# A change to a kernel

A Trainium2 kernel in Tile for eight cores. Each change is traced through the code before it is run; then its result is given, and at the end why.

## The inputs

From the reference program:

~~~python
kernel_name = 'mk_decoder_postln_d1_seqx_r8_6158b8'
~~~

The reference program's inputs, by name, type and shape, before any split over the cores:

~~~text
x: bfloat16 [32, 64, 128]
ctx_1024: bfloat16 [32, 64, 128]
L0_attn_in_proj_w: bfloat16 [384, 128]
L0_attn_in_proj_b: bfloat16 [384]
L0_attn_out_proj_w: bfloat16 [128, 128]
L0_attn_out_proj_b: bfloat16 [128]
L0_xattn_Wq: bfloat16 [128, 128]
L0_xattn_bq: bfloat16 [128]
L0_xattn_Wk: bfloat16 [128, 128]
L0_xattn_bk: bfloat16 [128]
L0_xattn_Wv: bfloat16 [128, 128]
L0_xattn_bv: bfloat16 [128]
L0_xattn_Wo: bfloat16 [128, 128]
L0_xattn_bo: bfloat16 [128]
L0_ffn_sW1: bfloat16 [1, 128, 512]
L0_ffn_sb1: bfloat16 [1, 512]
L0_ffn_sW2: bfloat16 [1, 512, 128]
L0_ffn_sb2: bfloat16 [1, 128]
L0_ffn_rW1: bfloat16 [15, 128, 256]
L0_ffn_rb1: bfloat16 [15, 256]
L0_ffn_rW2: bfloat16 [15, 256, 128]
L0_ffn_rb2: bfloat16 [15, 128]
L0_ffn_gW: bfloat16 [128, 15]
L0_ffn_gb: bfloat16 [15]
~~~

## The kernel

This version passes the check below.

~~~python
from concourse import mybir
import numpy as np
import ml_dtypes
AF = mybir.ActivationFunctionType
ALU = mybir.AluOpType
AX = mybir.AxisListType
BF = mybir.dt.bfloat16
F32 = mybir.dt.float32
EPS = 1e-5
def input_shard_spec():
    ax = ("core_a", "core_b", "hbm")
    return {"x": (None, ax, None), "ctx_1024": (ax, None, None)}
def _consts():
    p = np.arange(128)
    ident = np.eye(128)
    maskq = ((p[:, None] % 32) // 8 == np.arange(4)[None, :]).astype(np.float64)
    sel = np.zeros((128, 8, 32))
    for g in range(4):
        for b in range(8):
            sel[32 * g + b, b, :] = -1.0
    res = np.eye(128)
    res[0:127, 127] = -1.0
    res[127, :] = 0.0
    parts = [maskq, -ident, sel.reshape(128, 256), res, 2.0 * res]
    return np.concatenate(parts, axis=1).astype(ml_dtypes.bfloat16)
def kernel(tc, ins, outs):
    with tc.manual_schedule():
        _body(tc, ins, outs)
def _body(tc, ins, outs):
    nc = tc.nc
    out = outs[0]
    V, A, G, SP = nc.vector, nc.scalar, nc.gpsimd, nc.sync
    def mm(o, l, r, start=True, stop=True, tp=None):
        return nc.tensor.matmul(o, lhsT=l, rhs=r, start=start, stop=stop, skip_group_check=True, tile_position=tp)
    T = nc.tensor.transpose
    cd = nc.inline_tensor(_consts(), name="kconsts")
    with tc.sbuf_pool(name="sb", bufs=1) as pool, tc.psum_pool(name="ps", bufs=1) as pp:
        def sb(name, shape, dt=BF):
            return pool.tile(shape, dt, name=name)
        def ps(name, shape, bank, dt=F32):
            return pp.tile(shape, dt, name=name, offset=2048 * bank)
        xs = [sb(f"xs{t}", [128, 128]) for t in range(2)]
        xv = ins["x"].rearrange("s (t b) e -> t b s e", t=2)
        ct = sb("ct", [128, 644])
        ws = sb("ws", [128, 2, 128])
        wv = sb("wv", [128, 128])
        bz = sb("bz", [128, 640])
        cs = sb("cs", [128, 2, 128])
        wos = sb("wos", [128, 128])
        wx = sb("wx", [128, 2, 128])
        NW = 512 + 3840
        W = sb("W", [128, NW + 144])
        Wb = sb("Wb", [128, NW + 144])
        bxt = sb("bxt", [128, 4, 32])
        wop = sb("wop", [128, 2, 8, 128])
        vxb = sb("vxb", [128, 2, 16, 2, 32])
        res = sb("res", [128, 2, 128])
        rb2 = sb("rb2", [128, 128])
        gbf = sb("gbf", [128, 2, 128])
        w2s = sb("w2s", [128, 4, 128])
        w2r = sb("w2r", [128, 15, 2, 128])
        G.dma_start(out=xs[1][:], in_=xv[1])
        V.memset(bz[:].bitcast(F32), 0.0)
        ident = sb("ident", [128, 128])[:]
        G.memset(ident, 0.0)
        G.affine_select(out=ident, in_=ident, compare_op=ALU.not_equal, fill=1.0, base=0, pattern=[[-1, 128]],
                        channel_multiplier=1)
        wsv = ins["L0_attn_in_proj_w"].rearrange("(k p) i -> p k i", p=128)
        SP.dma_start(out=ws[:, 0:2], in_=wsv[:, 0:2])
        SP.dma_start(out=xs[0][:], in_=xv[0])
        SP.dma_start(out=bz[0:1, 0:384], in_=ins["L0_attn_in_proj_b"][:].unsqueeze(0))
        SP.dma_start(out=ct[:], in_=cd[:, 0:644])
        A.preload_act_table_set("natural_log_exp_and_others")
        SP.dma_start(out=wv[:], in_=wsv[:, 2])
        SP.dma_start(out=cs[:], in_=ins["ctx_1024"].rearrange("n t e -> (n t) e").rearrange("(t p) e -> p t e", p=128))
        SP.dma_start(out=wos[:], in_=ins["L0_attn_out_proj_w"][:, :])
        for i, k in ((1, "v"), (0, "k")):
            SP.dma_start(out=wx[:, i, :], in_=ins["L0_xattn_W" + k][:, :])
        SP.dma_start(out=W[0:127, NW + 16:NW + 144], in_=ins["L0_xattn_Wq"][0:127, :])
        SP.dma_start(out=Wb[0:127, NW + 16:NW + 144], in_=ins["L0_xattn_Wq"][127:128, :].to_broadcast([127, 128]))
        SP.dma_start(out=W[0:127, 0:512], in_=ins["L0_ffn_sW1"][0, 0:127, :])
        SP.dma_start(out=Wb[0:127, 0:512], in_=ins["L0_ffn_sW1"][0, 127:128, :].to_broadcast([127, 512]))
        def load_w(e0, e1):
            n = e1 - e0
            SP.dma_start(out=W[0:127, 512 + 256 * e0:512 + 256 * e1].rearrange("d (e f) -> d e f", e=n),
                         in_=ins["L0_ffn_rW1"][e0:e1, 0:127, :].rearrange("e d f -> d e f"))
        def load_wb(e0, e1):
            n = e1 - e0
            SP.dma_start(out=Wb[0:127, 512 + 256 * e0:512 + 256 * e1].rearrange("d (e f) -> d e f", e=n),
                         in_=ins["L0_ffn_rW1"][e0:e1, 127:128, :].rearrange("e d f -> d e f").to_broadcast([127, n, 256]))
        load_w(0, 7)
        load_wb(0, 7)
        load_w(7, 15)
        SP.dma_start(out=W[0:127, NW:NW + 15], in_=ins["L0_ffn_gW"][0:127, :])
        SP.dma_start(out=Wb[0:127, NW:NW + 15], in_=ins["L0_ffn_gW"][127:128, :].to_broadcast([127, 15]))
        ones = sb("ones", [128, 256])
        V.memset(ones[:], 1.0)
        V.memset(bxt[:].rearrange("p j d -> p (j d)").bitcast(F32), 0.0)
        epst = sb("epst", [128, 1], F32)
        V.memset(epst[:], EPS)
        mhalf = sb("mhalf", [128, 1], F32)
        V.memset(mhalf[:], -0.5)
        nm = sb("nm", [128, 4, 32])
        V.memset(nm[:], 0.0)
        vXf = sb("vX", [128, 1152])
        vX = vXf[:].rearrange("p (a q h b c) -> p a q h b c", a=2, q=4, h=4, b=4)
        V.memset(vXf[:].bitcast(F32), 0.0)
        yc1 = sb("yc1", [128, 2, 128])
        dr1 = [sb(f"dr1{t}", [128, 128]) for t in range(2)]
        x1s = sb("x1s", [128, 256])
        V.memset(x1s[96:128, :], 1.0)
        x2T = [sb(f"x2T{p}", [128, 128]) for p in range(2)]
        for p in range(2):
            V.memset(x2T[p][96:128, :], 1.0)
        G.dma_start(out=bz[0:1, 512:640], in_=ins["L0_xattn_bv"][:].unsqueeze(0))
        G.dma_start(out=bxt[0:16, :, 0:8], in_=ins["L0_xattn_bk"].rearrange("(c d) -> c d", d=8).unsqueeze(1).to_broadcast([16, 4, 8]))
        G.dma_start(out=bz[0:1, 384:512], in_=ins["L0_attn_out_proj_b"][:].unsqueeze(0))
        G.dma_start(out=W[127:128, NW + 16:NW + 144], in_=ins["L0_xattn_bq"][:].unsqueeze(0))
        G.dma_start(out=Wb[127:128, NW + 16:NW + 144], in_=cd[127:128, 388:516])
        wqp = sb("wqp", [128, 16, 32])
        G.memset(wqp[:].rearrange("p c d -> p (c d)").bitcast(F32), 0.0)
        for b4 in range(4):
            V.memset(vX[32 * b4:32 * b4 + 32, :, :, :, b4, 8:9].rearrange("p a q h c -> p (a q h) c"), 1.0)
        def late_loads():
            G.memset(rb2[:].bitcast(F32), 0.0)
            G.memset(gbf[:].rearrange("p a e -> p (a e)").bitcast(F32), 0.0)
            G.dma_start(out=res[0:127], in_=cd[0:127, 388:644].rearrange("p (a c) -> p a c", a=2))
            G.dma_start(out=res[127:128, 0, :], in_=ins["L0_xattn_bo"][:].unsqueeze(0))
            G.dma_start(out=res[127:128, 1, :], in_=ins["L0_ffn_sb2"][:, :])
            G.memset(wop[:].rearrange("p n c d -> p (n c d)").bitcast(F32), 0.0)
            wo2 = ins["L0_xattn_Wo"].rearrange("(g c d) e -> g d c e", g=2, c=8)
            for g in range(2):
                for n2 in range(2):
                    r = 64 * g + 32 * n2
                    G.dma_start(out=wop[r:r + 8, n2, :, :], in_=wo2[g])
        def late_loads2():
            G.dma_start(out=W[127:128, NW:NW + 15], in_=ins["L0_ffn_gb"][:].unsqueeze(0))
            G.dma_start(out=W[127:128, 0:512], in_=ins["L0_ffn_sb1"][:, :])
            G.dma_start(out=W[127:128, 512:NW], in_=ins["L0_ffn_rb1"].rearrange("e f -> (e f)").unsqueeze(0))
            G.dma_start(out=rb2[0:15], in_=ins["L0_ffn_rb2"][:, :])
        late_loads()
        def warm(cols, bank):
            wt = ps(f"warm{len(warms)}", [128, 512], bank)
            warms.append(wt)
            for c in range(cols, 0, -512):
                c = min(c, 512)
                mm(wt[:, 0:c], ident, ct[:, 0:c])
        warms = []
        def fold(a, b, eng=V):
            eng.tensor_tensor(W[0:127, a:b], W[0:127, a:b], Wb[0:127, a:b], ALU.subtract)
        maskq = ct[:, 0:4]
        negi = ct[:, 4:132]
        sel = ct[:, 132:388]
        xT = sb("xT", [128, 256])
        pwT = ps("pwT", [128, 2, 128], 5, BF)
        for k in range(2):
            T(pwT[:, k, :], ws[:, k, :], ident)
        for t in (0, 1):
            pxT = ps(f"pxT{t}", [128, 128], 4 if t == 0 else 2, BF)
            T(pxT[:], xs[t][:], ident)
            V.tensor_copy(xT[:, 128 * t:128 * t + 128], pxT[:])
        pQ = [ps(f"pQ{k}", [128, 256], 6 - 3 * k) for k in range(2)]
        maskf = sb("maskf", [128, 4], F32)
        V.tensor_copy(maskf[:], maskq)
        wT = sb("wT", [128, 3, 128])
        A.copy(wT[:, 0:2], pwT[:])
        pK = ps("pK", [128, 256], 7)
        pV = ps("pV", [128, 2, 128], 4)
        for t_ in pQ:
            mm(t_[:], bz[:, 0:128], ones[:], stop=False)
        for t_, c in ((pQ[1], 0), (pQ[0], 0), (pK, 1)):
            mm(t_[:], wT[:, c, :], xT[:], start=(c == 1))
        pwV = ps("pwV", [128, 128], 5, BF)
        T(pwV[:], wv[:], ident)
        kT = sb("kT", [128, 8, 32])
        qbd = sb("qbd", [128, 8, 4, 32])
        pQv = [t_[:].rearrange("p (b s) -> p b s", b=8) for t_ in pQ]
        qv = V.tensor_tensor(qbd[:, :, 0:2].rearrange("p b h s -> p h b s"),
                             pQv[0].unsqueeze(1).to_broadcast([128, 2, 8, 32]),
                             maskq[:, 0:2].unsqueeze(2).unsqueeze(3).to_broadcast([128, 2, 8, 32]), ALU.mult)
        for h in (2, 3):
            qa = A.activation(qbd[:, :, h], pQv[1], AF.Copy, scale=maskf[:, h:h + 1])
            tc.declare_no_dep(qa.ins, qv.ins, reason="disjoint heads")
        A.copy(kT[:].rearrange("p b s -> p (b s)"), pK[:])
        V.tensor_copy(wT[:, 2], pwV[:])
        V.memset(vxb[:, 0].rearrange("p h n d -> p (h n d)"), 0.0)
        S1a = ps("S1a", [128, 4, 512], 0)
        for hq in range(4):
            r = slice(32 * hq, 32 * hq + 32)
            for b in range(8):
                mm(S1a[:, hq, 32 * b:32 * b + 32], qbd[r, b].rearrange("p h s -> p (h s)"), kT[r, b, :], tp=(32 * hq, 0))
        for bh in range(2):
            mm(pV[:, bh, :], ones[:, 0:128], bz[:, 256:384], start=(bh == 0), stop=False)
            mm(pV[:, bh, :], xT[:, 128 * bh:128 * bh + 128], wT[:, 2, :], start=False)
        cT = sb("cT", [128, 256])
        nmT = sb("nmT", [128, 128])
        wop_perm = sb("wosp", [128, 4, 4, 8])
        pT = sb("pT", [128, 4, 256])
        V.tensor_copy(wop_perm[:], wos[:].rearrange("o (hq h d) -> o h hq d", hq=4, h=4))
        S1c = ps("S1c", [128, 2, 512], 5)
        S1b = [S1c[:, :, 0:256], S1a[:, 0:2, 256:512]]
        pnT = [ps("pnT0", [128, 128], 7, BF)[:], S1a[:, 2, 256:320].bitcast(BF)]
        red = []
        def s1b(a):
            for k in range(2):
                r = slice(64 * a + 32 * k, 64 * a + 32 * k + 32)
                for bh in range(2):
                    for b4 in range(4):
                        b = 4 * bh + b4
                        m_ = mm(S1b[a][32 * b4:32 * b4 + 32, k, 128 * bh:128 * bh + 128], kT[r, b, :],
                                qbd[r, b].rearrange("p h s -> p (h s)"), start=(bh == 0), stop=False, tp=(64 * a + 32 * k, 32 * b4))
                        if a:
                            tc.declare_no_dep(m_.ins, red[1].ins, reason="other banks")
        def shift1(a):
            for k in range(2):
                r = slice(64 * a + 32 * k, 64 * a + 32 * k + 32)
                for bh in range(2):
                    mm(S1b[a][:, k, 128 * bh:128 * bh + 128], sel[r, 128 * bh:128 * bh + 128], nmT[r, :],
                       start=False, tp=(64 * a + 32 * k, 0))
        def exp1(a):
            A.activation(pT[:, 2 * a:2 * a + 2, :], S1b[a], AF.Exp, scale=8.0 ** -0.5)
        def vx_copy(b4, eng):
            r = slice(32 * b4, 32 * b4 + 32)
            eng(vX[r, :, :, :, b4, 0:8].rearrange("p a q h d -> p (a q h) d"), pV[r].rearrange("p a (g d) -> p (a g) d", d=8))
        for a in range(2):
            red.append(V.tensor_reduce(nm[:, 2 * a:2 * a + 2, 0:8],
                            S1a[:, 2 * a:2 * a + 2, 0:256].rearrange("p q (b k) -> p q b k", k=32), AX.X, ALU.max))
        s1b(0)
        vx_copy(0, A.copy)
        T(pnT[0][0:64, :], nm[:, 0:2].rearrange("p q b -> p (q b)"), ident)
        A.copy(nmT[0:64, :], pnT[0][0:64, :])
        s1b(1)
        vx_copy(1, A.copy)
        T(pnT[1], nm[:].rearrange("p q b -> p (q b)"), ident)
        shift1(0)
        exp1(0)
        V.tensor_copy(nmT[64:128, :], pnT[1][64:128, :])
        shift1(1)
        vx_copy(2, V.tensor_copy)
        vx_copy(3, V.tensor_copy)
        exp1(1)
        pcT = ps("pcT", [128, 256], 7, BF)
        for t in range(2):
            T(pcT[:, 128 * t:128 * t + 128], cs[:, t, :], ident)
        V.tensor_copy(cT[:].rearrange("e (n r h) -> e n r h", n=4, r=4), pcT[:].rearrange("e (n h r) -> e n r h", n=4, r=4))
        poW = ps("poW", [128, 128], 4, BF)
        T(poW[:], wop_perm[:].rearrange("o h q d -> o (h q d)"), ident)
        owT = sb("owT", [128, 128])
        V.tensor_copy(owT[:], poW[:])
        A1 = ps("A1", [128, 2, 4, 4, 9], 5)
        pKx = ps("pKx", [128, 16, 64], 6)
        def kbias(k):
            mm(pKx[:, 8 * k:8 * k + 8, :], bxt[:].rearrange("c j d -> c (j d)"),
               ident[:, 8 * k:8 * k + 8].unsqueeze(2).to_broadcast([128, 8, 64]), stop=False)
        pVr = ps("pVr", [128, 2, 128], 4)
        for a in range(2):
            for hq in (2 * a, 2 * a + 1):
                for bh in range(2):
                    for h in range(4):
                        mm(A1[32 * h:32 * h + 32, bh, hq], pT[:, hq, 128 * bh + 32 * h:128 * bh + 32 * h + 32],
                           vX[:, bh, hq, h], tp=(0, 32 * h))
        for p in range(2):
            mm(pVr[:, p, :], cT[:, 128 * p:128 * p + 128], wx[:, 1, :], start=(p == 0), stop=False)
            mm(pVr[:, p, :], ones[:, 0:128], bz[:, 512:640], start=False)
        vr = sb("vr", [128, 2, 128])
        A.copy(vr[:], pVr[:])
        vd = nc.dram_tensor("vscratch", [2, 2, 16, 4, 128], BF)
        for p in range(2):
            for n2 in range(2):
                SP.dma_start(out=vd[p, n2].rearrange("c r (h d) -> (r h) c d", d=8),
                             in_=vr[64 * n2:64 * n2 + 64, p].rearrange("t (c d) -> t c d", d=8))
        vc = sb("vc", [128, 2, 128])
        for n2 in range(2):
            SP.dma_start(out=vc[64 * n2:64 * n2 + 64], in_=vd[:, n2].rearrange("p c r f -> (c r) p f"))
        load_wb(7, 15)
        SP.dma_start(out=w2s[:], in_=ins["L0_ffn_sW2"][0].rearrange("(p k) d -> p k d", k=4))
        for e in range(0, 15, 3):
            SP.dma_start(out=w2r[:, e:e + 3], in_=ins["L0_ffn_rW2"][e:e + 3].rearrange("e (p j) d -> p e j d", j=2))
        pY = [ps(f"pY{t}", [128, 128], t) for t in range(2)]
        for t in range(2):
            mm(pY[t][:], xT[:, 128 * t:128 * t + 128], ident, stop=False)
            mm(pY[t][:], ones[:, 0:128], bz[:, 384:512], start=False, stop=False)
        kbias(0)
        rc = sb("rc", [128, 2, 4, 4], F32)
        V.reciprocal(rc[:], A1[:, :, :, :, 8])
        om = sb("om", [128, 2, 4, 4, 8])
        oT = sb("oT", [128, 2, 128])
        for t in range(2):
            V.tensor_tensor(om[:, t].rearrange("p b q d -> p q b d"), A1[:, t, :, :, 0:8],
                            rc[:, t].unsqueeze(3).to_broadcast([128, 4, 4, 8]), ALU.mult)
        for t in range(2):
            V.transpose(oT[:, t, :], om[:, t].rearrange("p b q d -> p (b q d)"))
            mm(pY[t][:], oT[:, t, :], owT[:], start=False)
        def heads8(pt, wsrc, src, m=8, cr=range(16)):
            for c in cr:
                for j in range(4):
                    mm(pt[32 * j:32 * j + m, c, :], wsrc[:, m * c:m * c + m], src(j),
                       start=(m == 32 and c % 8 == 0), tp=(0, 32 * j))
        cTv = cT[:].rearrange("e (n r hh j) -> e n hh j r", n=4, hh=4, j=4)
        csrc = lambda j: cTv[:, :, :, j, :]
        kbias(1)
        heads8(pKx, wx[:, 0], csrc)
        warm(512, 4)
        st = sb("l1s", [128, 2, 6], F32)
        mv = sb("l1m", [128, 2, 2], F32)
        rs = sb("l1r", [128, 2], F32)
        for t in range(2):
            V.bn_stats(st[:, t, :], pY[t][:])
        for t in range(2):
            V.bn_aggr(mv[:, t, :], st[:, t, :])
        A.activation(rs[:], mv[:, :, 1], AF.Ln, bias=epst[:])
        A.activation(rs[:], rs[:], AF.Exp, scale=-0.5)
        x1sv = x1s[:].rearrange("e (s b) -> e b s", b=8)
        px1 = [ps(f"px1{t}", [128, 128], 2 + t) for t in range(2)]
        for t in range(2):
            V.tensor_scalar(yc1[:, t, :], pY[t][:], mv[:, t, 0:1], None, ALU.subtract)
        V.tensor_scalar(dr1[0][:], ident, rs[:, 0:1], None, ALU.mult)
        V.tensor_scalar(dr1[1][:], ident, rs[:, 1:2], None, ALU.mult)
        V.tensor_tensor(wqp[:, :, 0:8], W[:, NW + 16:NW + 144].rearrange("e (c d) -> e c d", d=8),
                        Wb[:, NW + 16:NW + 144].rearrange("e (c d) -> e c d", d=8), ALU.subtract)
        for t in range(2):
            mm(px1[t][:], yc1[:, t, :], dr1[t][:])
            cp = A.copy if t == 0 else V.tensor_copy
            cp(x1sv[0:127, 4 * t:4 * t + 4, :], px1[t][0:127].rearrange("e (b s) -> e b s", b=4))
        x1r = sb("x1r", [128, 8, 32])
        with tc.collective(replica_groups=[list(range(8))], shared_outs=[x1r[:]], sems=1) as cc:
            cc.remote_dma_broadcast_einops(x1r[:], x1s[:], remote_sem=cc.sems[0], rearrange="R p (S c) -> S p R c")
            cc.wait_inc(cc.sems[0], 16, acquire=[x1r[:]])
        warm(1536, 4)
        def pm(t):
            return t.rearrange("p c (g r) -> p c g r", r=4)
        kx = sb("kx", [128, 16, 16, 4])
        qx = sb("qx", [128, 16, 16, 4])
        A.copy(kx[:].rearrange("p g c r -> p c g r"), pm(pKx[:]))
        V.memset(vxb[:, 1].rearrange("p h n d -> p (h n d)"), 0.0)
        fold(0, 2304)
        x1tok = sb("x1tok", [128, 4, 8, 8])
        G.tensor_copy(x1tok[:], x1r[:].rearrange("e R (n b) -> e n R b", n=4))
        for n2 in range(2):
            r = slice(64 * n2, 64 * n2 + 64)
            G.tensor_copy(vxb[r, :, :, n2, 0:8], vc[r].rearrange("q p (h d) -> q p h d", d=8))
        late_loads2()
        x1v = x1r[:].rearrange("e (hh jl) (n jh r) -> e hh jl n jh r", jl=2, n=4, jh=2)
        pQx = ps("pQx", [128, 16, 64], 4)
        heads8(pQx, wqp[:].rearrange("e c d -> e (c d)"),
               lambda j: x1v[:, :, j // 2, :, j % 2, :].rearrange("e hh n r -> e n hh r"), m=32)
        warm(1024, 0)
        qes = []
        qd = qx[:].rearrange("p g c r -> p c g r")
        for g in range(2):
            for k, eng in ((0, A.copy), (1, V.tensor_copy if g == 0 else A.copy)):
                qe = eng(qd[:, 8 * k:8 * k + 8, 8 * g:8 * g + 8], pm(pQx[:])[:, 8 * k:8 * k + 8, 8 * g:8 * g + 8])
                for o, oe in qes:
                    if (oe == A.copy) != (eng == A.copy) and (g, k) != (1, 1):
                        tc.declare_no_dep(qe.ins, o.ins, reason="disjoint heads")
                qes.append((qe, eng))
        kxv = kx[:].rearrange("p (n hh) c r -> p n hh (c r)", n=4)
        qxv = qx[:].rearrange("p (n hh) c r -> p n hh (c r)", n=4)
        S2 = [ps(f"S2{p}", [128, 4, 512], 4 * p) for p in range(2)]
        S2v = [S2[p][:, :, 0:256].rearrange("p j (h t) -> p j h t", h=4) for p in range(2)]
        E = [sb(f"E{p}", [128, 4, 4, 64]) for p in range(2)]
        En = [sb(f"En{p}", [128, 4, 4, 64]) for p in range(2)]
        ea = {}
        mx = sb("mx", [128, 2, 64])
        rcx = sb("rcx", [128, 2, 64])
        for p in range(2):
            if p == 1:
                warm(1536, 6)
            for n2 in range(2):
                n = 2 * p + n2
                for hh in range(4):
                    for j in range(4):
                        r = slice(32 * j, 32 * j + 8)
                        mm(S2v[p][64 * n2:64 * n2 + 64, j, hh, :], kxv[r, n, hh], qxv[r, n, hh],
                           start=(hh == 0), stop=False, tp=(32 * j, 64 * n2))
        def shift_exp(p):
            for k in range(2):
                for j in (2 * k, 2 * k + 1):
                    m_ = mm(S2v[p][:, j], negi, mx[:, p, :].unsqueeze(1).to_broadcast([128, 4, 64]), start=False)
                    if k == 1:
                        tc.declare_no_dep(m_.ins, ea[p, 0].ins, reason="other banks")
                ea[p, k] = A.activation(E[p][:, 2 * k:2 * k + 2].rearrange("p j h t -> p j (h t)"),
                                        S2[p][:, 2 * k:2 * k + 2, 0:256], AF.Exp, scale=128.0 ** -0.5)
        def norm(p):
            pD = S2[p][:, 0, 256:320]
            for i in range(16):
                m_ = mm(pD, ident, E[p][:, i // 4, i % 4, :], start=(i == 0), stop=(i == 15))
                if i < 8:
                    tc.declare_no_dep(m_.ins, ea[p, 1].ins, reason="other banks, other half of E")
        def recip(p):
            pD = S2[p][:, 0, 256:320]
            with nc.allow_low_precision(reason="softmax weights are bf16"):
                V.reciprocal(rcx[:, p, :], pD)
        def en(p, k, eng=V):
            h2 = slice(2 * k, 2 * k + 2)
            eng.tensor_tensor(En[p][:, :, h2, :], E[p][:, :, h2, :],
                            rcx[:, p, :].unsqueeze(1).unsqueeze(1).to_broadcast([128, 4, 2, 64]), ALU.mult)
        for p in range(2):
            V.tensor_reduce(mx[:, p, :], S2v[p].rearrange("p j h t -> p t j h"), AX.XY, ALU.max)
        shift_exp(0)
        norm(0)
        recip(0)
        en(0, 0)
        en(0, 1)
        shift_exp(1)
        obx = sb("obx", [128, 2, 8, 16, 4])
        A2 = [[ps(f"A2{p}{k}", [128, 8, 32], 4 * p + 1 + k) for k in range(2)] for p in range(2)]
        py = [ps(f"py{p}", [128, 128], 4 * p + 3) for p in range(2)]
        mvs = {}
        def x2_center(p):
            V.tensor_scalar(yc2[:, p, :], py[p][:], mvs[f"l2{p}"][0][:, 0:1], None, ALU.subtract)
        def x2_diag(p):
            V.tensor_scalar(dr2[:, p, :], ident, mvs[f"l2{p}"][1][:], None, ALU.mult)
        yc2 = sb("yc2", [128, 2, 128])
        dr2 = sb("dr2", [128, 2, 128])
        def ln_stats(name, y, act=False):
            s_ = sb(name + "s", [128, 6], F32)
            m_ = sb(name + "m", [128, 2], F32)
            r_ = sb(name + "r", [128, 1], F32)
            V.bn_stats(s_[:], y)
            V.bn_aggr(m_[:], s_[:])
            if act:
                A.activation(r_[:], m_[:, 1:2], AF.Ln, bias=epst[:])
                A.activation(r_[:], r_[:], AF.Exp, scale=-0.5)
                mvs[name] = (m_, r_)
                if name == "l20":
                    A.preload_act_table_set("gelu_and_others")
                return
            G.tensor_scalar(r_[:], m_[:, 1:2], EPS, None, ALU.add)
            G.tensor_tensor(r_[:], r_[:], mhalf[:], ALU.pow)
            mvs[name] = (m_, r_)
        def x1res(p):
            mm(py[p][:], x1tok[:, 2 * p:2 * p + 2].rearrange("e n R b -> e (n R b)"), res[:, 0, :], stop=False)
        def xattn(p, k):
            for h in range(8 * k, 8 * k + 8):
                for g in range(2):
                    mm(A2[p][h // 8][64 * g:64 * g + 64, h % 8, :], vxb[:, p, h].rearrange("q n d -> q (n d)"),
                       En[p][:, h % 4, h // 4, 32 * g:32 * g + 32], tp=(0, 64 * g))
        def obx_copy(p, k, eng):
            eng(obx[:, p, :, 8 * k:8 * k + 8].rearrange("q c h r -> q h c r"),
                A2[p][k][:].rearrange("q h (c r) -> q h c r", c=8))
        def outproj(p):
            for c in range(8):
                for n2 in range(2):
                    mm(py[p][64 * n2:64 * n2 + 64, :], obx[:, p, c].rearrange("q h r -> q (h r)"), wop[:, n2, c, :],
                       start=False, tp=(0, 64 * n2))
        x1res(0)
        xattn(0, 0)
        xattn(0, 1)
        fold(2304, 3584)
        fold(3584, NW + 15, G)
        obx_copy(0, 0, A.copy)
        obx_copy(0, 1, V.tensor_copy)
        norm(1)
        outproj(0)
        recip(1)
        en(1, 1, G)
        ln_stats("l20", py[0][:], act=True)
        en(1, 0)
        x2_center(0)
        x2_diag(0)
        warm(1536, 0)
        x1res(1)
        xattn(1, 0)
        obx_copy(1, 0, V.tensor_copy)
        def x2_finish(p):
            px2 = ps(f"px2{p}", [128, 128], 4 * p)
            mm(px2[:], yc2[:, p, :], dr2[:, p, :])
            V.tensor_copy(x2T[p][0:127, :], px2[0:127, :])
        gate = sb("gate", [128, 2, 15], F32)
        gT = [sb(f"gT{p}", [128, 128]) for p in range(2)]
        pl = {}
        def logits(p):
            pl[p] = ps(f"pl{p}", [128, 15], 3 + p)
            mm(pl[p][:], x2T[p][:], W[:, NW:NW + 15])
        rt = {n: sb("rt" + n, [128, 2, k], F32) for n, k in
              (("m8", 8), ("d", 15), ("th", 15), ("msk", 15), ("den", 15), ("ex", 15), ("sm", 1))}
        def router(p):
            m8, d, th, msk, den, ex, sm = (rt[n][:, p, :] for n in ("m8", "d", "th", "msk", "den", "ex", "sm"))
            lg = pl[p][:]
            V.max(m8, lg)
            V.tensor_tensor(d, lg, m8[:, 0:1].to_broadcast([128, 15]), ALU.subtract)
            V.tensor_tensor(msk, lg, m8[:, 2:3].to_broadcast([128, 15]), ALU.is_ge)
            yield
            A.activation(th, d, AF.Tanh, scale=0.5)
            yield
            V.tensor_scalar(den, th, -1.0, 1.0, ALU.mult, ALU.add)
            V.reciprocal(den, den)
            yield
            V.scalar_tensor_tensor(ex, th, 1.0, den, ALU.add, ALU.mult)
            V.tensor_reduce(sm, ex, AX.X, ALU.add)
            V.tensor_tensor(ex, ex, msk, ALU.mult)
            yield
            V.reciprocal(sm, sm)
            V.tensor_tensor(gate[:, p, :], ex, sm.to_broadcast([128, 15]), ALU.mult)
            V.tensor_copy(gbf[:, p, 0:15], gate[:, p, :])
            yield
        w1sv = W[:, 0:512].rearrange("d (p k) -> d k p", k=4)
        w1rv = W[:, 512:NW].rearrange("d (e p j) -> d e j p", e=15, j=2)
        units = [[("s", k) for k in range(4)]]
        units += [[("r", e, j) for e in range(2 * v, min(2 * v + 2, 15)) for j in range(2)] for v in range(8)]
        NU = len(units)
        order = [list(range(NU)), list(range(1, NU)) + [0]]
        ygroups = [(1, 2), (3, 4), (5, 6), (7, 8)]
        yidx = {v: q for q, grp in enumerate(ygroups) for v in grp}
        hbs, Ys, ygs = {}, {}, {}
        F = [None, None]
        def up(u):
            p, v = u // NU, order[u // NU][u % NU]
            unit = units[v]
            H = ps(f"H{u}", [128, 4, 128], u % 4)
            for k, ch in enumerate(unit):
                w = w1sv[:, ch[1], :] if ch[0] == "s" else w1rv[:, ch[1], ch[2], :]
                mm(H[:, k, :], w, x2T[p][:], start=(k == 0))
            hb = sb(f"hb{u}", [128, 4, 128])
            pg = H[:, 3, 0:64].bitcast(BF)
            if v == NU - 1:
                T(pg, gbf[:, p, :], ident)
            A.activation(hb[:, 0:len(unit), :], H[:, 0:len(unit), :], AF.Gelu)
            if v == NU - 1:
                A.copy(gT[p][:], pg)
            if u == 2 * NU - 1:
                A.preload_act_table_set("natural_log_exp_and_others")
            hbs[u] = hb
        def resid(p):
            F[p] = ps(f"F{p}", [128, 128], 5 - p)
            mm(F[p][:], x2T[p][:], res[:, 1, :], start=True, stop=False)
        def down(u):
            p, v = u // NU, order[u // NU][u % NU]
            unit, hb = units[v], hbs[u]
            if v == 0:
                for k in range(4):
                    mm(F[p][:], hb[:, k, :], w2s[:, k, :], start=False, stop=False)
                return
            q = yidx[v]
            grp = ygroups[q]
            e0 = 2 * (grp[0] - 1)
            if v == grp[0]:
                Ys[p, q] = ps(f"Y{p}{q}", [128, 4, 128], 6 + q % 2)
            Y = Ys[p, q]
            for k in range(0, len(unit), 2):
                e = unit[k][1]
                for j in range(2):
                    mm(Y[:, e - e0, :], hb[:, k + j, :], w2r[:, e, j, :], start=(v == grp[0] and k == 0 and j == 0), stop=False)
        def gated(p, q):
            e0 = 2 * (ygroups[q][0] - 1)
            ne = min(4, 15 - e0)
            yg = sb(f"yg{p}{q}", [128, 4, 128])
            V.tensor_tensor(yg[:, 0:ne, :], Ys[p, q][:, 0:ne, :],
                            gate[:, p, e0:e0 + ne].unsqueeze(2).to_broadcast([128, ne, 128]), ALU.mult)
            if p == 1 and q < 2:
                V.tensor_tensor(yg[:, 0:2, :], yg[:, 0:2, :], yg[:, 2:4, :], ALU.add)
                ne = 2
            while ne > (1 if q < 2 else 2) and p == 0 and q < 3:
                h = ne // 2
                G.tensor_tensor(yg[:, 0:h, :], yg[:, 0:h, :], yg[:, ne - h:ne, :], ALU.add)
                ne = ne - h
            ygs[p, q] = (yg, ne)
        def acc(p, q):
            yg, ne = ygs[p, q]
            for k in range(ne):
                mm(F[p][:], ident, yg[:, k, :], start=False)
        def bias2(p):
            mm(F[p][:], gT[p][:], rb2[:], start=False)
        def stats3(p):
            ln_stats(f"l3{p}", F[p][:], act=(p == 1))
            V.tensor_scalar(yc3[p][:], F[p][:], mvs[f"l3{p}"][0][:, 0:1], None, ALU.subtract)
        pieces = [[(0, 128)], [(0, 64), (64, 128)]]
        ov = out.rearrange("(R p n) (u q) e -> p (n u) R (q e)", R=8, p=2, q=4)
        every = [[sb(f"every{p}{k}", [(b - a) // 4, 8, 512]) for k, (a, b) in enumerate(pieces[p])] for p in range(2)]
        yo = [sb(f"yo{p}", [128, 128]) for p in range(2)]
        def finish(p):
            if p:
                V.tensor_scalar(yo[p][:], yc3[p][:], mvs[f"l3{p}"][1][:], None, ALU.mult)
            else:
                A.activation(yo[p][:], yc3[p][:], AF.Copy, scale=mvs[f"l3{p}"][1][:])
            with tc.collective(replica_groups=[list(range(8))], shared_outs=[t[:] for t in every[p]], sems=len(pieces[p])) as cc:
                for k, (a, b) in enumerate(pieces[p]):
                    cc.remote_dma_broadcast_einops(every[p][k][:], yo[p][a:b], remote_sem=cc.sems[k],
                                                   repeat="R (p q) f -> S p R (q f)", sizes={"q": 4})
                for k, (a, b) in enumerate(pieces[p]):
                    cc.wait_inc(cc.sems[k], 16, acquire=[every[p][k][:]])
                    SP.dma_start(out=ov[p, a // 4:b // 4], in_=every[p][k][:])
        yc3 = [sb(f"yc3{p}", [128, 128], F32) for p in range(2)]
        rg = [router(p) for p in range(2)]
        x2_finish(0)
        xattn(1, 1)
        logits(0)
        obx_copy(1, 1, V.tensor_copy)
        next(rg[0])
        up(0)
        next(rg[0])
        up(1)
        up(2)
        outproj(1)
        next(rg[0])
        ln_stats("l21", py[1][:])
        resid(0)
        next(rg[0])
        x2_center(1)
        next(rg[0])
        def rstep(p):
            return lambda: next(rg[p])
        mid = {1: [lambda: x2_diag(1)], 3: [lambda: x2_finish(1)], 4: [lambda: logits(1), rstep(1)], 5: [rstep(1)], 6: [rstep(1)],
               8: [rstep(1)]}
        post = {2: [lambda: gated(0, 0)], 4: [lambda: gated(0, 1)], 6: [lambda: gated(0, 2)],
                7: [lambda: resid(1), lambda: acc(0, 0)],
                8: [lambda: gated(0, 3), rstep(1)], 9: [lambda: acc(0, 1), lambda: bias2(0)],
                10: [lambda: gated(1, 0), lambda: acc(0, 3), lambda: acc(0, 2), lambda: stats3(0)], 12: [lambda: gated(1, 1)],
                13: [lambda: finish(0)], 14: [lambda: gated(1, 2), lambda: acc(1, 0)],
                16: [lambda: gated(1, 3), lambda: acc(1, 1), lambda: bias2(1), lambda: acc(1, 2)],
                17: [lambda: acc(1, 3), lambda: stats3(1)]}
        for d in range(2 * NU):
            if d + 3 < 2 * NU:
                up(d + 3)
            for f in mid.get(d, ()):
                f()
            down(d)
            for f in post.get(d, ()):
                f()
        finish(1)
~~~

## The check

Each version is built for the chip and then run in the instruction-level simulator with its race detector on. The run must end, and the outputs must be finite and agree with the reference within bounds. A version can fail by a data race, a semaphore race, a deadlock, NaN or inf, wrong values, a read of memory that it has not written, or a refusal by the build. The simulator fills memory that was never written with NaN and refuses most reads of bytes that still belong to an earlier tile. Tile gives a tile its slot at its first write; tiles of one tag take their slots in the order in which the code first writes them, while other ready work may be reordered; a deadlock over slots is found when the kernel is built.

## Change 1, to the kernel above

~~~diff
--- before.py
+++ after.py
@@ -356,56 +356,72 @@
                 qes.append((qe, eng))
         kxv = kx[:].rearrange("p (n hh) c r -> p n hh (c r)", n=4)
         qxv = qx[:].rearrange("p (n hh) c r -> p n hh (c r)", n=4)
-        S2 = [ps(f"S2{p}", [128, 4, 512], 4 * p) for p in range(2)]
-        S2v = [S2[p][:, :, 0:256].rearrange("p j (h t) -> p j h t", h=4) for p in range(2)]
-        E = [sb(f"E{p}", [128, 4, 4, 64]) for p in range(2)]
-        En = [sb(f"En{p}", [128, 4, 4, 64]) for p in range(2)]
-        ea = {}
+        E0 = [sb(f"E0{t}", [128, 4, 4, 32]) for t in range(2)]
+        En0 = [sb(f"En0{t}", [128, 4, 4, 32]) for t in range(2)]
+        E1 = sb("E1", [128, 4, 4, 64])
+        En1 = sb("En1", [128, 4, 4, 64])
         mx = sb("mx", [128, 2, 64])
         rcx = sb("rcx", [128, 2, 64])
-        for p in range(2):
-            if p == 1:
-                warm(1536, 6)
+        def scores(p, view, q):
             for n2 in range(2):
                 n = 2 * p + n2
                 for hh in range(4):
                     for j in range(4):
                         r = slice(32 * j, 32 * j + 8)
-                        mm(S2v[p][64 * n2:64 * n2 + 64, j, hh, :], kxv[r, n, hh], qxv[r, n, hh],
+                        mm(view[64 * n2:64 * n2 + 64, j, hh, :], kxv[r, n, hh], qxv[r, n, hh, q],
                            start=(hh == 0), stop=False, tp=(32 * j, 64 * n2))
-        def shift_exp(p):
+        S2h = [ps(f"S2h{t}", [128, 4, 512], 4 * t) for t in range(2)]
+        S2hv = [S2h[t][:, :, 0:128].rearrange("p j (h t) -> p j h t", h=4) for t in range(2)]
+        pDh = [S2h[0][:, t, 256:288] for t in range(2)]
+        q2 = [slice(32 * t, 32 * t + 32) for t in range(2)]
+        for t in range(2):
+            scores(0, S2hv[t], q2[t])
+        for t in range(2):
+            V.tensor_reduce(mx[:, 0, q2[t]], S2hv[t].rearrange("p j h t -> p t j h"), AX.XY, ALU.max)
+        for t in range(2):
+            for j in range(4):
+                mm(S2hv[t][:, j], negi, mx[:, 0, q2[t]].unsqueeze(1).to_broadcast([128, 4, 32]), start=False)
+            A.activation(E0[t][:].rearrange("p j h t -> p j (h t)"), S2h[t][:, :, 0:128], AF.Exp, scale=128.0 ** -0.5)
+        def rcp(o, i):
+            with nc.allow_low_precision(reason="softmax weights are bf16"):
+                V.reciprocal(o, i)
+        for t in range(2):
+            for i in range(16):
+                mm(pDh[t], ident, E0[t][:, i // 4, i % 4, :], start=(i == 0), stop=(i == 15))
+            if t == 0:
+                for _ in range(2):
+                    mm(S2h[0][:, 2, 256:512], ident, ct[:, 0:256])
+            rcp(rcx[:, 0, q2[t]], pDh[t])
+            V.tensor_tensor(En0[t][:].rearrange("p j h t -> p (j h) t"), E0[t][:].rearrange("p j h t -> p (j h) t"),
+                            rcx[:, 0, q2[t]].unsqueeze(1).to_broadcast([128, 16, 32]), ALU.mult)
+        S2 = ps("S2", [128, 4, 512], 4)
+        S2v = S2[:, :, 0:256].rearrange("p j (h t) -> p j h t", h=4)
+        scores(1, S2v, slice(0, 64))
+        for _ in range(4):
+            mm(S2h[0][:, 3, 256:512], ident, ct[:, 0:256])
+        V.tensor_reduce(mx[:, 1, :], S2v.rearrange("p j h t -> p t j h"), AX.XY, ALU.max)
+        ea = {}
+        def shift_exp():
             for k in range(2):
                 for j in (2 * k, 2 * k + 1):
-                    m_ = mm(S2v[p][:, j], negi, mx[:, p, :].unsqueeze(1).to_broadcast([128, 4, 64]), start=False)
+                    m_ = mm(S2v[:, j], negi, mx[:, 1, :].unsqueeze(1).to_broadcast([128, 4, 64]), start=False)
                     if k == 1:
-                        tc.declare_no_dep(m_.ins, ea[p, 0].ins, reason="other banks")
-                ea[p, k] = A.activation(E[p][:, 2 * k:2 * k + 2].rearrange("p j h t -> p j (h t)"),
-                                        S2[p][:, 2 * k:2 * k + 2, 0:256], AF.Exp, scale=128.0 ** -0.5)
-        def norm(p):
-            pD = S2[p][:, 0, 256:320]
+                        tc.declare_no_dep(m_.ins, ea[0].ins, reason="other banks")
+                ea[k] = A.activation(E1[:, 2 * k:2 * k + 2].rearrange("p j h t -> p j (h t)"),
+                                     S2[:, 2 * k:2 * k + 2, 0:256], AF.Exp, scale=128.0 ** -0.5)
+        pD = S2[:, 0, 256:320]
+        def norm():
             for i in range(16):
-                m_ = mm(pD, ident, E[p][:, i // 4, i % 4, :], start=(i == 0), stop=(i == 15))
+                m_ = mm(pD, ident, E1[:, i // 4, i % 4, :], start=(i == 0), stop=(i == 15))
                 if i < 8:
-                    tc.declare_no_dep(m_.ins, ea[p, 1].ins, reason="other banks, other half of E")
-        def recip(p):
-            pD = S2[p][:, 0, 256:320]
-            with nc.allow_low_precision(reason="softmax weights are bf16"):
-                V.reciprocal(rcx[:, p, :], pD)
-        def en(p, k, eng=V):
+                    tc.declare_no_dep(m_.ins, ea[1].ins, reason="other banks, other half of E")
+        def en(k):
             h2 = slice(2 * k, 2 * k + 2)
-            eng.tensor_tensor(En[p][:, :, h2, :], E[p][:, :, h2, :],
-                            rcx[:, p, :].unsqueeze(1).unsqueeze(1).to_broadcast([128, 4, 2, 64]), ALU.mult)
-        for p in range(2):
-            V.tensor_reduce(mx[:, p, :], S2v[p].rearrange("p j h t -> p t j h"), AX.XY, ALU.max)
-        shift_exp(0)
-        norm(0)
-        recip(0)
-        en(0, 0)
-        en(0, 1)
-        shift_exp(1)
+            V.tensor_tensor(En1[:, :, h2, :], E1[:, :, h2, :],
+                            rcx[:, 1, :].unsqueeze(1).unsqueeze(1).to_broadcast([128, 4, 2, 64]), ALU.mult)
         obx = sb("obx", [128, 2, 8, 16, 4])
-        A2 = [[ps(f"A2{p}{k}", [128, 8, 32], 4 * p + 1 + k) for k in range(2)] for p in range(2)]
-        py = [ps(f"py{p}", [128, 128], 4 * p + 3) for p in range(2)]
+        A2 = [[ps(f"A2{p}{k}", [128, 8, 32], (2 if p == 0 else 5) + k) for k in range(2)] for p in range(2)]
+        py = [ps(f"py{p}", [128, 128], 7 * p) for p in range(2)]
         mvs = {}
         def x2_center(p):
             V.tensor_scalar(yc2[:, p, :], py[p][:], mvs[f"l2{p}"][0][:, 0:1], None, ALU.subtract)
@@ -431,11 +447,11 @@
             mvs[name] = (m_, r_)
         def x1res(p):
             mm(py[p][:], x1tok[:, 2 * p:2 * p + 2].rearrange("e n R b -> e (n R b)"), res[:, 0, :], stop=False)
-        def xattn(p, k):
-            for h in range(8 * k, 8 * k + 8):
-                for g in range(2):
-                    mm(A2[p][h // 8][64 * g:64 * g + 64, h % 8, :], vxb[:, p, h].rearrange("q n d -> q (n d)"),
-                       En[p][:, h % 4, h // 4, 32 * g:32 * g + 32], tp=(0, 64 * g))
+        def xattn(p, hs, gs):
+            for h in hs:
+                for g in gs:
+                    rhs = En0[g][:, h % 4, h // 4, :] if p == 0 else En1[:, h % 4, h // 4, 32 * g:32 * g + 32]
+                    mm(A2[p][h // 8][64 * g:64 * g + 64, h % 8, :], vxb[:, p, h].rearrange("q n d -> q (n d)"), rhs, tp=(0, 64 * g))
         def obx_copy(p, k, eng):
             eng(obx[:, p, :, 8 * k:8 * k + 8].rearrange("q c h r -> q h c r"),
                 A2[p][k][:].rearrange("q h (c r) -> q h c r", c=8))
@@ -444,27 +460,22 @@
                 for n2 in range(2):
                     mm(py[p][64 * n2:64 * n2 + 64, :], obx[:, p, c].rearrange("q h r -> q (h r)"), wop[:, n2, c, :],
                        start=False, tp=(0, 64 * n2))
+        xattn(0, range(16), [0])
         x1res(0)
-        xattn(0, 0)
-        xattn(0, 1)
-        fold(2304, 3584)
+        xattn(0, range(16), [1])
         fold(3584, NW + 15, G)
         obx_copy(0, 0, A.copy)
-        obx_copy(0, 1, V.tensor_copy)
-        norm(1)
+        obx_copy(0, 1, A.copy)
+        shift_exp()
         outproj(0)
-        recip(1)
-        en(1, 1, G)
+        fold(2304, 3584)
         ln_stats("l20", py[0][:], act=True)
-        en(1, 0)
         x2_center(0)
         x2_diag(0)
-        warm(1536, 0)
-        x1res(1)
-        xattn(1, 0)
-        obx_copy(1, 0, V.tensor_copy)
+        norm()
+        warm(512, 0)
         def x2_finish(p):
-            px2 = ps(f"px2{p}", [128, 128], 4 * p)
+            px2 = ps(f"px2{p}", [128, 128], 1 + 3 * p)
             mm(px2[:], yc2[:, p, :], dr2[:, p, :])
             V.tensor_copy(x2T[p][0:127, :], px2[0:127, :])
         gate = sb("gate", [128, 2, 15], F32)
@@ -584,26 +595,30 @@
         yc3 = [sb(f"yc3{p}", [128, 128], F32) for p in range(2)]
         rg = [router(p) for p in range(2)]
         x2_finish(0)
-        xattn(1, 1)
+        rcp(rcx[:, 1, :], pD)
         logits(0)
-        obx_copy(1, 1, V.tensor_copy)
-        next(rg[0])
+        en(0)
         up(0)
+        en(1)
         next(rg[0])
         up(1)
+        next(rg[0])
+        x1res(1)
+        xattn(1, range(8), range(2))
+        obx_copy(1, 0, V.tensor_copy)
         up(2)
-        outproj(1)
-        next(rg[0])
-        ln_stats("l21", py[1][:])
+        xattn(1, range(8, 16), range(2))
+        obx_copy(1, 1, V.tensor_copy)
         resid(0)
-        next(rg[0])
-        x2_center(1)
         next(rg[0])
         def rstep(p):
             return lambda: next(rg[p])
-        mid = {1: [lambda: x2_diag(1)], 3: [lambda: x2_finish(1)], 4: [lambda: logits(1), rstep(1)], 5: [rstep(1)], 6: [rstep(1)],
-               8: [rstep(1)]}
-        post = {2: [lambda: gated(0, 0)], 4: [lambda: gated(0, 1)], 6: [lambda: gated(0, 2)],
+        def stats2():
+            outproj(1)
+            ln_stats("l21", py[1][:])
+        mid = {5: [lambda: x2_finish(1)], 6: [lambda: logits(1), rstep(1)], 7: [rstep(1)], 8: [rstep(1)], 9: [rstep(1)]}
+        post = {0: [stats2, rstep(0), rstep(0)], 1: [lambda: x2_center(1)], 3: [lambda: x2_diag(1)],
+                2: [lambda: gated(0, 0)], 4: [lambda: gated(0, 1)], 6: [lambda: gated(0, 2)],
                 7: [lambda: resid(1), lambda: acc(0, 0)],
                 8: [lambda: gated(0, 3), rstep(1)], 9: [lambda: acc(0, 1), lambda: bias2(0)],
                 10: [lambda: gated(1, 0), lambda: acc(0, 3), lambda: acc(0, 2), lambda: stats3(0)], 12: [lambda: gated(1, 1)],
~~~

### Trace

1. Hunks in order.
 - Hunk 1a: `S2[0]`, `E[0]`, `En[0]` become half-width pairs: `S2h[0]` (banks 0-3), `S2h[1]` (banks 4-7), `E0[t]`, `En0[t]`. The p=0 denominators `pDh` sit in `S2h[0]` banks 0 and 1, columns 256:288.
 - Hunk 1b: filler matmuls write `S2h[0]` banks 2 and 3, columns 256:512. `S2` (p=1) takes banks 4-7, with `E1`, `En1`.
 - Hunk 1c: `A2[0]` moves to banks 2, 3, `A2[1]` to 5, 6, `py[0]` to 0, `py[1]` to 7.
 - Hunk 2: `xattn` takes head and half lists.
 - Hunk 3: order of `xattn`, `x1res`, folds, `shift_exp`, `norm`; `px2` moves to banks 1 and 4.
 - Hunk 4: prologue order, router steps, `mid` and `post` tables.

2. Half-width scores. `mm(view[64 * n2:64 * n2 + 64, j, hh, :], kxv[r, n, hh], qxv[r, n, hh, q], start=(hh == 0), ...)`. For t=0, n2=0, hh=0, j=0: lhsT is 8 partitions by 64, rhs 8 by 32, output 64 partitions by 32 columns in bank 0. For the last trip, t=1, n2=1, hh=3, j=3: bank 7, partitions 64-127, columns 96:128. Is a partial result cleared by a later `start`? hh=0 is the first write in bank j for those two quadrants, and hh=1..3 use disjoint columns whose bits are clear, so they overwrite. Row tile j only writes bank j, so different row tiles never share a bank. That satisfies the Trainium skill's PSUM page on row tiles.

3. Shift and exponent for p=0. `mm(S2hv[t][:, j], negi, mx[:, 0, q2[t]]...to_broadcast([128, 4, 32]), start=False)` outputs 128 columns, all with bits set by step 2, so it adds. Output and rhs both count 4×32. The reduce writes `mx[:, 0, 0:32]` and then `32:64` before the respective shifts. `A.activation(E0[t]...)` reads [128,4,128] and writes [128,4,128]. Shapes agree.

4. Are `S2h[0]` and `S2h[1]` laid over live tiles? `S2h[1]` covers banks 4-7, which held `pQx` (4096 bytes, banks 4-5) and `pKx` (banks 6-7). Their readers, the `kx` copy and four `qe` copies, are all issued above and feed `kxv` and `qxv`. `S2h[0]` lies over warm-up tiles and `px1`, whose copies feed `x1s` far earlier.

5. Denominators. `pDh[0]` is bank 0 and `pDh[1]` bank 1, both of `S2h[0]`. Does `start=(i == 0)` destroy scores not yet exponentiated? Its rhs is `E0[t]`; the t=0 exponent has read banks 0-3 before `E0[0]` exists, and on the t=1 trip `E0[1]` comes from a later ACT instruction, ScalarE being strict FIFO by the TensorE page. So the clear follows the reads. While V reads `pDh[0]` in bank 0, the PE writes fillers to bank 2 and `pDh[1]` to bank 1: different banks, no collision.

6. Fillers. `mm(S2h[0][:, 2, 256:512], ident, ct[:, 0:256])` covers bytes 1024 to 2048 of bank 2, within the bank; bank 3 likewise. Each uses the default start, clearing only bits of banks whose sums are finished. Nobody reads those columns. `ct` is fully loaded (644 columns).

7. `En0[t]`: both inputs are viewed [128,16,32], the reciprocal broadcast to the same. The half index must match the consumer: `xattn` uses `En0[g]` for p=0 and `En1[..., 32*g:32*g+32]` for p=1. `En0[g]` came from query columns 32g to 32g+32, the same half the old slice took. Values agree.

8. `S2` over `S2h[1]`. Last access of `S2h[1]` is the t=1 exponent, since `pDh` is in `S2h[0]`. `scores(1, S2v, slice(0, 64))` is written after, and no later line names `S2h[1]`. The size is 8 KiB at offset 8192, ending at 16384 exactly, as the old `S2[1]` did.

9. Hidden orders. In `shift_exp`, the k=1 shifts write banks 6, 7 and waive the edge on `ea[0]`, which reads banks 4, 5 and writes `E1[:, 0:2]`: nothing shared. In `norm`, i<8 reads `E1[:, 0:2]` and writes bank 4, waiving `ea[1]`, which reads banks 6, 7 and writes `E1[:, 2:4]`. The edge on `ea[0]` is kept through `E1` and bank 4. For i=8..15 the edge on `ea[1]` remains.

10. `py[0]` in bank 0. `x1res(0)` starts it after `pDh[0]` was read (rcp feeds `En0[0]`). Does anything start another group in bank 0 before `outproj(0)`? Between them are `xattn` (banks 2, 3), the G fold, two copies and the shifts (banks 4-7). None touches bank 0. `warm(512, 0)` comes after `x2_center(0)`, the last reader of `py[0]`.

11. `A2[0]` in banks 2, 3: first write follows the last filler on the same engine in program order. Each matmul is its own group, so the second pass for g=1 cannot corrupt g=0, which only loses bits. Both `obx_copy` on A follow both passes.

12. Banks in the prologue. `px20` bank 1 lies over finished `S2h[0]`. `rcp(rcx[:, 1, :], pD)` is the last `S2` access. `pl0` bank 3 lies over `A2[0][1]`, already copied. `H0` bank 0, `H1` bank 1 (after the `px20` copy), `H2` bank 2. First writes over `S2`: `x1res(1)` bank 7 and `xattn(1, ...)` banks 5, 6, both after `rcp`. Heads 0-7 need `h//4` 0 and 1, written by `en(0)`; heads 8-15 need `en(1)`; both are issued earlier.

13. `py[1]` stays open in bank 7 from `x1res(1)` until `stats2` at `post[0]`. In between: banks 5, 6, 2, then `resid(0)` bank 5 (over `A2[1][0]`, already copied), `up(3)` bank 3, `down(0)` bank 5. None starts in bank 7. `up(3)` takes bank 3 from `pl0`, whose readers are all in the first router step, issued before `up(1)`.

14. Main loop. `rg[0]` steps: three in the prologue, two in `post[0]`, five in all, matching five yields. The fifth writes `gate[:, 0]` before `gated(0, 0)` in `post[2]`, and `gbf[:, 0]` before `up(8)` at d=5. `rg[1]`: mid 6, 7, 8, post 8, mid 9, again five; `gated(1, 0)` is at post 10 and `up(16)` at d=13.
 `x2_center(1)` post 1, `x2_diag(1)` post 3, `x2_finish(1)` mid 5. First reader of `x2T[1]` is `up(9)`, at the head of d=6. That is one trip later, so written in time.

15. Later banks. `Y00` bank 6 at d=1 follows `obx_copy(1, 1)`. `Y01` bank 7 at `down(3)` follows `x2_center(1)` at post 1, the last `py[1]` reader. Bank 4 goes `S2`, `px21` (d=5), `pl1` (d=6, read in the same `rstep`), `F[1]` (post 7): each is consumed before the next.

16. Moved work. `fold(2304, 3584)` covers experts 7-11, read first by `up(4)` at d=1; the G fold to NW+15 precedes `logits(0)`. `shift_exp` is issued before `ln_stats("l20")`, so its Exp precedes the gelu table preload. SBUF: two 1024-byte tiles plus 2048 replace 4096, for E and En alike; no growth. No name `S2v[p]`, `recip` or `E[p]` survives.

17. Weighing: no fault found on any path. The riskiest access is `py[1]` sitting open in bank 7 up to `post[0]` while `Y01` waits for the same bank; `post` entry 1, `x2_center(1)`, ahead of `down(3)`, closes it. The forecast is that the version passes, the remaining doubt being builder behaviour over overlapping explicit offsets.

Verdict before the run: it passes the check (chance of passing: 90 in 100).

### Result

The version passed the check.

## Why change 1 passed

A near version deadlocked:

~~~text
concourse.bass_interp.DeadlockException: Deadlock detected!
Tile py1_745 (needed by I-835, InstMatmult from kernel.py::34) is waiting for a slot of tag 'offset=14336 bytes=2048 bufs=1 align_bytes=32' of pool 'ps' (bufs=1); live tiles on the bytes of that tag's free slots: S2_705.
If tiles on the same bytes must be live at the same time, give one of them other bytes, for example with offset= or a larger ring window.
Core 0, ins I-854, InstMatmult from kernel.py::34 deadlocked waiting for instruction I-835, InstMatmult from kernel.py::34 to start in instruction I-854
[cut]
~~~

From that version to this one (the hunks that bear on the fault; 4 others are left out):

~~~diff
--- before.py
+++ after.py
@@ -473,5 +475,4 @@
         norm()
         warm(512, 0)
-        x1res(1)
         def x2_finish(p):
             px2 = ps(f"px2{p}", [128, 128], 1 + 3 * p)
@@ -603,4 +604,5 @@
         up(1)
         next(rg[0])
+        x1res(1)
         xattn(1, range(8), range(2))
         obx_copy(1, 0, V.tensor_copy)
~~~

The tightest place is bank 7. `S2` fills banks 4-7, and `py[1]` starts at 7 × 2048 = 14336 with its first write in `x1res(1)`. `S2` frees its bytes only after its last reader, `rcp(rcx[:, 1, :], pD)`. This version issues `x2_finish(0)`, then that `rcp`, and `x1res(1)` later, so the write that needs the slot stands behind the read that frees it.

The near version called `x1res(1)` right after `warm(512, 0)`, ahead of `x2_finish(0)` and `rcp`. Its message says `py1_745`, needed by matmul I-835, waits for offset 14336 while `S2_705` is live. The likely cycle: I-835 waits for `rcp`; `rcp` stands behind the x2T `tensor_copy` of `x2_finish(0)` on VectorE; that copy needs the `px2` matmul; and that matmul stands behind I-835 on TensorE. The message names I-854 as waiting for I-835 to start, but not which matmul it is.

The message shows the bytes still held by `S2_705`; that Tile releases a tile only after all its accesses is not in the message; the written order on TensorE and VectorE comes from the kernel's `tc.manual_schedule()`. In the original kernel `recip(1)` stood before `x1res(1)`.

On a chip. No chip run of this version is shown, and a pass in the simulator leaves that open.

The trace in hindsight. The forecast was right. Step 12 decided it: `rcp` is "the last `S2` access", and `x1res(1)` in bank 7 comes after it.

Step 1 is false in "`A2[1]` to 5, 6" and "`py[1]` to 7" as moves: the old code gives 4 × 1 + 1 + k = 5, 6 and 4 × 1 + 3 = 7. Likewise `px2` for p=1 was already in bank 4. Only `A2[0]`, `py[0]` and the p=0 `px2` moved.

Step 11 is wrong that the g=1 pass makes g=0 lose bits: g=1 writes partitions 64-127, and a start clears bits only in the quadrants its matmul writes, so the bits of g=0 on partitions 0-63 stay. Step 4 is incomplete: bank 1 of `S2h[0]` lies over `pY[1]`, which is neither a warm-up tile nor `px1`; its last reader, the `yc1` subtraction, is issued far earlier, so the conclusion holds.

Step 17 ranked the `Y01` handover as the riskiest; the near run broke at the handover from `S2` to `py[1]` instead. The result settles the doubt about overlapping explicit offsets for this order. No step rested on left-out lines.

To carry over. When, under `tc.manual_schedule()`, a tile at an explicit PSUM offset reuses bytes of a live tile, check that the old tile's last access, and everything queued before that access, comes ahead of the new tile's first write without needing anything queued behind that write.
